# A change to a kernel

A Trainium2 kernel in raw Bass. Each change is traced through the code before it is run; then its result is given, and at the end why.

## The inputs

From the reference program:

~~~python
kernel_name = 'mk_seq_postln_d1_jaxref_r8_39c0b5'
~~~

The reference program's inputs, by name, type and shape:

~~~text
L0_attn_x: float32 [1, 2048, 128]
L0_attn_W_dq: float32 [64, 128]
L0_attn_W_uq: float32 [128, 64]
L0_attn_W_dkv: float32 [64, 128]
L0_attn_W_uk: float32 [128, 64]
L0_attn_W_uv: float32 [128, 64]
L0_attn_W_o: float32 [128, 128]
L0_ffn_w_router: float32 [128, 8]
L0_ffn_wi: float32 [8, 128, 512]
L0_ffn_wo: float32 [8, 512, 128]
~~~

## The kernel

This version passes the check below. Parts that the changes do not touch are left out, as marked.

~~~python
from contextlib import ExitStack
import numpy as np
import concourse.bass as bass
from concourse import mybir
P = 128
T, C = 2048, 128
HEADS, HD = 16, 8
LAT = 64
QUERIES = 512
SUPERS = T // QUERIES
TILES = T // P
QT = QUERIES // P
HG = 4
GROUPS = HEADS // HG
UNITS = SUPERS * GROUPS
PARTS = 3
STORES = (PARTS + 2, PARTS)
MROW = 126
VC = HD + 1
PRING = 6
AHEAD = 2
LAG = 2
BIG = -1e38
EXPERTS, FF, CAP = 8, 512, 80
MOE_GROUPS = 2
MT = TILES // MOE_GROUPS
SLOTS = EXPERTS * CAP
ZERO_ROW = SLOTS
TRASH = SLOTS + 1
IN_ROWS = TRASH + 2 * MT * P
FC = FF // P
ST = SLOTS // P
EPS = 1e-5
F32, BF16, U32 = mybir.dt.float32, mybir.dt.bfloat16, mybir.dt.uint32
ALU = mybir.AluOpType
ACT = mybir.ActivationFunctionType
AX = mybir.AxisListType
def super_of(u):
    return u // GROUPS
def unit_steps(u):
    return QT * (super_of(u) + 1)
STEPS = [(u, j) for u in range(UNITS) for j in range(unit_steps(u))]
FIRST = [sum(unit_steps(v) for v in range(u)) for u in range(UNITS + 1)]
NSTEP = len(STEPS)
def first_query(u, j):
    return P * max(0, j - QT * super_of(u))
def is_diagonal(u, j):
    return j >= QT * super_of(u)
def max_items(u):
    return [(qt, h, c) for qt in range(QT) for h in range(HG) for c in range(super_of(u) + 1)]
ITEMS_BEFORE = [0]
for _u in range(UNITS):
    ITEMS_BEFORE.append(ITEMS_BEFORE[-1] + len(max_items(_u)))
def woven():
    out = [[[], [], [], []] for _ in STEPS]
    for u in range(UNITS - AHEAD):
        n, gaps = ITEMS_BEFORE[u + AHEAD + 1] - ITEMS_BEFORE[u + AHEAD], 4 * (unit_steps(u) - 1)
        for i in range(n):
            gap = i * gaps // n
            out[FIRST[u] + gap // 4][gap % 4].append(ITEMS_BEFORE[u + AHEAD] + i)
    return out
WOVEN = woven()
ALL_ITEMS = [(u, *it) for u in range(UNITS) for it in max_items(u)]
# ... lines 64 to 85 left out
        for half in range(2):
# ... lines 87 to 89 left out
SCHEDULE = schedule()
LAST = max(x[0] for x in SCHEDULE)
TASKS = [[x[1:] for x in SCHEDULE if x[0] == b] for b in range(LAST + 1)]
ORDERED = [x for b in TASKS for x in b]
CONSUMER = {"max_turn": "vector", "y_turn": "vector", "x1_turn": "scalar", "logits": "vector", "count": "vector",
            "in_turn": "scalar", "expert_h": "scalar", "expert_o": "vector"}
TURNS = [x for x in ORDERED if x[0] in CONSUMER]
TURN = {x: n for n, x in enumerate(TURNS)}
TAIL_TURN = sum(1 for b in TASKS[:NSTEP + LAG] for x in b if x[0] in CONSUMER)
TAIL_BANKS = (7, 0, 1, 2, 3, 4, 5)
def bank_of(n):
    return 7 if n < TAIL_TURN else TAIL_BANKS[(n - TAIL_TURN) % len(TAIL_BANKS)]
def emptied(n):
    return sum(1 for m in range(n + 1) if CONSUMER[TURNS[m][0]] == CONSUMER[TURNS[n][0]])
def norm_count(key):
    return [x[1] for x in ORDERED if x[0] == "norm_ln"].index(key) + 1
def program(nc, x_d, wdq_d, wuq_d, wdkv_d, wuk_d, wuv_d, wo_d, router_d, wi_d, wo2_d, out_d):
    ctx = ExitStack()
    with ctx:
        def sb(name, shape, dt=F32):
            return ctx.enter_context(nc.sbuf_tensor(name, shape, dt))
        def sem(name):
            return ctx.enter_context(nc.semaphore(name))
        parts_d = [nc.dram_tensor(f"parts_{n}", (HEADS, STORES[i] * HD, T), BF16, kind="Internal").ap() for i, n in enumerate("kq")]
        exp_in_d = [nc.dram_tensor(f"exp_in_{g}", (IN_ROWS, C), F32, kind="Internal").ap() for g in range(MOE_GROUPS)]
        exp_out_d = [nc.dram_tensor(f"exp_out_{g}", (SLOTS + 1, C), F32, kind="Internal").ap() for g in range(MOE_GROUPS)]
        kT = sb("kT", [P, HEADS, T], BF16)
        qT = [sb(f"qT{i}", [P, HEADS, QUERIES], BF16) for i in range(2)]
        v = sb("v", [P, TILES, HEADS, VC])
        probs = [sb(f"probs{i}", [P, 2, QUERIES]) for i in range(PRING)]
        x = sb("x", [P, TILES, C])
        x1 = sb("x1", [P, TILES, C])
        yT = [sb(f"yT{g}", [P, QUERIES]) for g in range(GROUPS)]
        wi = sb("wi", [P, EXPERTS, FF])
        wo2 = sb("wo2", [P, EXPERTS, FC, C])
        xT = wo2[:, :, :, :].rearrange("p e f c -> p (e f c)")[:, 0:T]
        wi_flat = wi[:, :, :].rearrange("p e f -> p (e f)")
        rest = [wi_flat[:, i * QUERIES:(i + 1) * QUERIES] for i in range(2)]
        split = [wi_flat[:, 1024 + i * 768:1024 + (i + 1) * 768].bitcast(BF16).rearrange("p (a t) -> p a t", a=PARTS)
                 for i in range(2)]
        router = sb("router", [C, EXPERTS])
        small = wo2[:, :, :, :].rearrange("p e f c -> p (e f c)")[:, T:2 * T]
        def early(i, rows, cols):
            return small[0:rows, i * C:i * C + cols]
        wdq, wuq, wdkv, wuk = early(0, LAT, C), early(1, C, LAT), early(2, LAT, C), early(3, C, LAT)
        wuv, wo, wuqT, woT = early(4, C, LAT), early(5, C, C), early(6, LAT, C), early(7, C, C)
        uq_uk, keffT, veff = early(8, LAT, LAT), early(9, LAT, C), early(10, LAT, C)
        qw, kw, vw = early(11, C, C), early(12, C, C), early(13, C, C)
        ident = sb("ident", [P, P])
        ident16 = sb("ident16", [P, P], BF16)
        ones16 = sb("ones16", [P, P], BF16)
        tri16 = sb("tri16", [P, P], BF16)
        later16 = sb("later16", [P, P], BF16)
        causal = sb("causal", [P, QUERIES])
        iota_e = sb("iota_e", [P, EXPERTS])
        trash1 = sb("trash1", [P, 2 * MT])
        unused = [sb(f"unused{i}", [P, QUERIES], BF16) for i in range(2)]
# ... lines 147 to 178 left out
        hT = [sb(f"hT{i}", [P, FC, CAP]) for i in range(2)]
        back2 = sb("back2", [P, MT, C])
        ein = back2[:, 0:ST, :]
        scT = [ctx.enter_context(nc.psum_tensor(f"scT{i}", [P, 2, QUERIES], F32)) for i in range(2)]
        sc = [ctx.enter_context(nc.psum_tensor(f"sc{i}", [P, QUERIES], F32)) for i in range(2)]
        acc = ctx.enter_context(nc.psum_tensor("acc", [P, QUERIES], F32))
        ms = ctx.enter_context(nc.psum_tensor("ms", [P, QUERIES], F32))
        BANKS = [scT[0][:, 0, :], scT[0][:, 1, :], scT[1][:, 0, :], scT[1][:, 1, :], sc[0][:, :], sc[1][:, :], acc[:, :], ms[:, :]]
        s_w = sem("s_w")
        s_router = sem("s_router")
        s_x = [sem(f"s_x{i}") for i in range(SUPERS)]
        s_ffw = sem("s_ffw")
        s_const = sem("s_const")
        s_const_v = sem("s_const_v")
        s_rows = sem("s_rows")
        w_made = sem("w_made")
        w_kept = sem("w_kept")
        xT_made = sem("xT_made")
        xT_kept = sem("xT_kept")
        kq_made = sem("kq_made")
        kq_hi = sem("kq_hi")
        kq_r1 = sem("kq_r1")
        kq_mid = sem("kq_mid")
        kq_lo = sem("kq_lo")
        parts_out = [sem(f"parts_out{i}") for i in range(2)]
        v_made = sem("v_made")
        v_kept = sem("v_kept")
        kq_in = [sem(f"kq_in{i}") for i in range(SUPERS)]
        sc_made = sem("sc_made")
        sc_used = sem("sc_used")
# ... lines 209 to 211 left out
        scT_made = sem("scT_made")
        exp_done = sem("exp_done")
        pv_done = sem("pv_done")
# ... lines 215 to 233 left out
        def turn_bank(task):
            return BANKS[bank_of(TURN[task])]
        def take_bank(eng, task):
            n = TURN[task]
            before = [m for m in range(n) if bank_of(m) == bank_of(n)]
            if before:
                eng.wait_ge(empty[CONSUMER[TURNS[before[-1]][0]]], emptied(before[-1]))
        def token_rows(d, a, b):
            return d[a * P:b * P, :].rearrange("(n p) c -> p n c", p=P)
        block = ctx.enter_context(nc.Block())
        @block.sync
        def _(sp):
            sp.dma_start(x[:, 0:QT, :], token_rows(x_d, 0, QT)).then_inc(s_x[0], 16)
            for dst, src in ((wuq, wuq_d), (wuk, wuk_d), (wo, wo_d), (wdq, wdq_d), (wuv, wuv_d), (wdkv, wdkv_d)):
                sp.dma_start(dst, src).then_inc(s_w, 16)
            for i in range(1, SUPERS):
                sp.dma_start(x[:, i * QT:(i + 1) * QT, :], token_rows(x_d, i * QT, (i + 1) * QT)).then_inc(s_x[i], 16)
            sp.dma_start(router[:, :], router_d).then_inc(s_router, 16)
            sp.wait_ge(s_const, 3)
            for g in range(MOE_GROUPS):
                sp.dma_start(exp_in_d[g][0:SLOTS, :].rearrange("(n p) c -> p n c", p=P),
                             causal[:, 0:C].unsqueeze(1).to_broadcast([P, ST, C])).then_inc(cleared, 16)
                sp.dma_start(exp_out_d[g][ZERO_ROW:ZERO_ROW + 1, :], causal[0:1, 0:C]).then_inc(cleared, 16)
            def store_part(i, n, part):
                for copy in range(part, PARTS + 2 * (n == 0), PARTS):
                    sp.dma_start(parts_d[n][:, copy * HD:(copy + 1) * HD, i * QUERIES:(i + 1) * QUERIES],
                                 split[n][:, part, :]).then_inc(parts_out[n], 16)
            def load_products(n, a, b, done):
                rows = PARTS * HD
                for turn in range(PARTS):
                    first = turn * HD if n == 0 else 0
                    dst = kT[:, :, a * QUERIES:b * QUERIES] if n == 0 else qT[a % 2][:, :, :]
                    sp.dma_start(dst[turn * rows:(turn + 1) * rows, :, :],
                                 parts_d[n][:, first:first + rows, a * QUERIES:b * QUERIES].rearrange("h r t -> r h t")
                                 ).then_inc(done, 16)
            for i in range(SUPERS):
                for part, ready in enumerate((kq_hi, kq_mid, kq_lo)):
                    for n in range(2):
                        sp.wait_ge(ready, 2 * i + n + 1)
                        store_part(i, n, part)
                if i == 0:
                    for n in range(2):
                        sp.wait_ge(s_rows, n + 1)
                        sp.wait_ge(parts_out[n], 16 * STORES[n])
                        load_products(n, 0, 1, kq_in[0])
                if i == 1:
                    sp.wait_ge(s_rows, 3)
                    sp.wait_ge(parts_out[1], 16 * STORES[1] * 2)
                    load_products(1, 1, 2, kq_in[1])
            sp.wait_ge(s_rows, 6)
            sp.wait_ge(parts_out[0], 16 * STORES[0] * SUPERS)
            for i in range(1, SUPERS):
                load_products(0, i, i + 1, kq_in[i])
            sp.wait_ge(parts_out[1], 16 * STORES[1] * SUPERS)
            sp.wait_ge(v_made, SUPERS)
            sp.dma_start(wi[:, :, :], wi_d.rearrange("e h f -> h e f")).then_inc(s_ffw, 16)
            sp.dma_start(wo2[:, :, :, :], wo2_d.rearrange("e (f p) h -> p e f h", p=P)).then_inc(s_ffw, 16)
            def max_to_rows(u):
                sp.wait_ge(maxT_kept, u + 1)
                q, g = qT[super_of(u) % 2], u % GROUPS
                for part in range(2):
                    sp.dma_start(q[MROW + part:MROW + part + 1, g * HG:(g + 1) * HG, :],
                                 maxT[u % 2][part * HG:(part + 1) * HG, :]).then_inc(max_in[u % 2], 16)
            for u in range(AHEAD):
                max_to_rows(u)
            for b in range(LAST + 1):
                for name, arg in TASKS[b]:
                    if name == "max_turn":
                        max_to_rows(arg)
                        if arg in (GROUPS + AHEAD, 2 * GROUPS + AHEAD):
                            s = super_of(arg) + 1
                            sp.wait_ge(scT_made, 2 * FIRST[GROUPS * (s - 1)])
                            load_products(1, s, s + 1, kq_in[s])
                    if name == "expert_o" and arg[1] in (EXPERTS // 2 - 1, EXPERTS - 1):
                        g, e = arg
# ... lines 309 to 343 left out
            def fill_k(i):
                rows = kT[P // 2:P, :, i * QUERIES:(i + 1) * QUERIES].bitcast(U32)
                nc.gpsimd.memset(rows, one_pair).then_inc(s_rows, 1)
# ... lines 347 to 357 left out
            def scatter(g):
                pool.wait_ge(slots_done, g + 1)
                pool.wait_ge(cleared, 16 * 4)
                for n in range(2 * MT):
                    pool.indirect_dma_start(exp_in_d[g][:, :], bass.IndirectOffsetOnAxis(slot_in[:, n:n + 1], 0),
                                            x1[:, g * MT + n % MT, :], None).then_inc(scattered[g], 16)
            def gather(g):
                pool.wait_ge(o_out, 16 * 2 * (g + 1))
                for n in range(2 * MT):
                    dst = x[:, g * MT + n, :] if n < MT else back2[:, n - MT, :]
                    pool.indirect_dma_start(dst, None, exp_out_d[g][:, :],
                                            bass.IndirectOffsetOnAxis(slot_out[:, n:n + 1], 0)).then_inc(gathered[g], 16)
# ... lines 370 to 376 left out
        def _(act):
            nc.scalar.preload_act_table_set("natural_log_exp_and_others")
            for i in range(SUPERS):
                for n in range(2):
                    k = 2 * i + n
                    act.wait_ge(kq_made, k + 1)
                    if i >= 1:
                        act.wait_ge(parts_out[n], 16 * STORES[n] * i)
                    nc.scalar.activation(split[n][:, 0, :], sc[n][:, :], ACT.Copy).then_inc(kq_hi, 1)
                    act.wait_ge(kq_r1, k + 1)
                    nc.scalar.activation(split[n][:, 1, :], rest[n], ACT.Copy).then_inc(kq_mid, 1)
                act.wait_ge(v_made, i + 1)
                act.wait_ge(s_const_v, 1)
                nc.scalar.activation(v[:, i * QT:(i + 1) * QT, :, 0:HD],
                                     scT[1][:, i % 2, :].rearrange("p (n h d) -> p n h d", n=QT, h=HEADS), ACT.Copy).then_inc(v_kept, 1)
            def exps(b):
                u, j = STEPS[b]
                width = QUERIES - first_query(u, j)
                for half in range(2):
                    n = 2 * b + half
                    act.wait_ge(scT_made, n + 1)
                    if n >= PRING:
                        act.wait_ge(pv_done, (n - PRING) // 2 + 1)
                    nc.scalar.activation(probs[n % PRING][:, :, 0:width], scT[n % 2][:, :, 0:width], ACT.Exp).then_inc(exp_done, 1)
            for b in range(LAST + 1):
                if b < NSTEP:
                    exps(b)
                for name, arg in TASKS[b]:
                    if name == "keep_y":
                        act.wait_ge(pv_done, FIRST[arg + 1])
                        if arg >= GROUPS:
                            act.wait_ge(turn_made, TURN[("y_turn", QT * super_of(arg) - 1)] + 1)
                        nc.scalar.activation(yT[arg % GROUPS][:, :], acc[:, :], ACT.Copy).then_inc(y_kept, 1)
                    if name == "norm_ln":
                        k = norm_count(arg)
                        act.wait_ge(var_ready, k)
                        nc.scalar.activation(lnv[:, :], var[:, :], ACT.Ln).then_inc(rs_ready, 1)
                        act.wait_ge(rs_ready, 2 * k - 1)
                        nc.scalar.activation(rs0[:, :], lnv[:, :], ACT.Exp, scale=-0.5).then_inc(rs_ready, 1)
                    if name == "x1_turn":
                        act.wait_ge(turn_made, TURN[(name, arg)] + 1)
# ... lines 418 to 424 left out
                    if name == "in_turn":
# ... lines 426 to 428 left out
                        nc.scalar.activation(einT[:, arg[1] * QUERIES:arg[1] * QUERIES + n], turn_bank((name, arg))[:, 0:n],
                                             ACT.Copy).then_inc(empty["scalar"], 1)
                    if name == "expert_h":
                        act.wait_ge(turn_made, TURN[(name, arg)] + 1)
                        if arg[0] * EXPERTS + arg[1] >= 2:
                            e = arg[0] * EXPERTS + arg[1] - 2
                            act.wait_ge(turn_made, TURN[("expert_o", (e // EXPERTS, e % EXPERTS))] + 1)
                        nc.scalar.activation(hT[arg[1] % 2][:, :, :], turn_bank((name, arg))[:, 0:FC * CAP].rearrange("p (f t) -> p f t", f=FC),
                                             ACT.Relu).then_inc(empty["scalar"], 1)
        @block.vector
        def _(dve):
            made = [0]
            def link(ins):
                made[0] += 1
                ins.then_inc(chain, 1)
                dve.wait_ge(chain, made[0])
            nc.vector.memset(v[:, :, :, HD:VC], 1.0).then_inc(s_const_v, 1)
            dve.wait_ge(w_made, 1)
            nc.vector.tensor_copy(wuqT, sc[0][0:LAT, 0:C]).then_inc(w_kept, 1)
            nc.vector.tensor_copy(woT, sc[0][:, C:2 * C]).then_inc(w_kept, 1)
            nc.vector.tensor_copy(uq_uk, sc[1][0:LAT, 0:LAT]).then_inc(w_kept, 1)
            dve.wait_ge(w_made, 2)
            nc.vector.tensor_scalar(qw, acc[:, 0:C], float(HD) ** -0.5, None, ALU.mult).then_inc(w_kept, 1)
            nc.vector.tensor_copy(keffT, ms[0:LAT, 0:C]).then_inc(w_kept, 1)
            nc.vector.tensor_copy(veff, ms[0:LAT, C:2 * C]).then_inc(w_kept, 1)
            dve.wait_ge(w_made, 3)
            nc.vector.tensor_copy(kw, scT[1][:, 1, 0:C]).then_inc(w_kept, 1)
            nc.vector.tensor_copy(vw, scT[1][:, 1, C:2 * C]).then_inc(w_kept, 1)
            nc.vector.memset(acc[:, :], 0.0).then_inc(s_const_v, 1)
            for i in range(SUPERS):
                dve.wait_ge(xT_made, i + 1)
                nc.vector.tensor_copy(xT[:, i * QUERIES:(i + 1) * QUERIES], scT[0][:, i % 2, :]).then_inc(xT_kept, 1)
                if i == 0:
                    continue
                for n in range(2):
                    k = 2 * (i - 1) + n
                    dve.wait_ge(kq_hi, k + 1)
                    if k >= 2:
                        dve.wait_ge(kq_mid, k - 1)
                    nc.vector.tensor_tensor(rest[n], sc[n][:, :], split[n][:, 0, :], ALU.subtract).then_inc(kq_r1, 1)
                for n in range(2):
                    k = 2 * (i - 1) + n
                    dve.wait_ge(kq_r1, k + 1)
                    dve.wait_ge(kq_mid, k + 1)
                    nc.vector.tensor_tensor(split[n][:, 2, :], rest[n], split[n][:, 1, :], ALU.subtract).then_inc(kq_lo, 1)
            for n in range(2):
                k = 2 * (SUPERS - 1) + n
                dve.wait_ge(kq_hi, k + 1)
                dve.wait_ge(kq_mid, k - 1)
                nc.vector.tensor_tensor(rest[n], sc[n][:, :], split[n][:, 0, :], ALU.subtract).then_inc(kq_r1, 1)
            for n in range(2):
                k = 2 * (SUPERS - 1) + n
                dve.wait_ge(kq_r1, k + 1)
                dve.wait_ge(kq_mid, k + 1)
                nc.vector.tensor_tensor(split[n][:, 2, :], rest[n], split[n][:, 1, :], ALU.subtract).then_inc(kq_lo, 1)
            def row_max(i):
                u, qt, h, c = ALL_ITEMS[i]
                dve.wait_ge(sc_made, i + 1)
                dst = part_max[u % 2][:, qt * HG + h, c:c + 1]
                if c < super_of(u):
                    nc.vector.tensor_reduce(dst, sc[i % 2][:, :], AX.X, ALU.max).then_inc(sc_used, 1)
                else:
                    w = (qt + 1) * P
                    if i >= 2:
                        dve.wait_ge(sc_used, i - 1)
                    nc.vector.tensor_tensor_reduce(unused[i % 2][:, 0:w], sc[i % 2][:, 0:w], causal[:, QUERIES - w:QUERIES], 1.0, 3 * BIG,
                                                   ALU.add, ALU.max, dst).then_inc(sc_used, 1)
            def max_rows(u):
                dve.wait_ge(sc_used, ITEMS_BEFORE[u + 1])
                if u >= 2:
                    if u < 2 + AHEAD:
                        dve.wait_ge(w_made, 4 + u - 2)
                    else:
                        dve.wait_ge(turn_made, TURN[("max_turn", u - 2)] + 1)
                link(nc.vector.tensor_reduce(neg_max[:, :], part_max[u % 2][:, :, 0:super_of(u) + 1], AX.X, ALU.max, negate=True))
                m = max16[u % 2]
                nm = neg_max[:, :].rearrange("p (q h) -> p q h", q=QT)
                link(nc.vector.tensor_copy(m[:, :, 0, :], nm))
                nc.vector.tensor_tensor(m[:, :, 1, :], nm, m[:, :, 0, :], ALU.subtract).then_inc(max_done, 1)
            def keep_maxT(u, bank):
                if u >= 2:
                    dve.wait_ge(max_in[u % 2], 32 * (u // 2))
                return nc.vector.tensor_copy(maxT[u % 2][:, :], bank.bitcast(BF16)[0:2 * HG, 0:QUERIES])
# ... lines 512 to 584 left out
            def combine(g, half):
                dve.wait_ge(gathered[g], 16 * 2 * MT)
                for q in range(QT):
                    i = half * QT + q
                    a, b = x[:, g * MT + i, :], back2[:, i, :]
                    link(nc.vector.scalar_tensor_tensor(a, a, gate[:, 0, i:i + 1], x1[:, g * MT + i, :], ALU.mult, ALU.add))
                    link(nc.vector.scalar_tensor_tensor(a, b, gate[:, 1, i:i + 1], a, ALU.mult, ALU.add))
                    link(nc.vector.bn_stats(stats[:, q, :], a))
                    link(nc.vector.bn_aggr(mv[:, q, :], stats[:, q, :]))
# ... lines 594 to 632 left out
        def _(pe):
# ... lines 634 to 636 left out
            nc.tensor.transpose(sc[0][:, C:2 * C], wo, ident[:, :])
            nc.tensor.matmul(sc[1][0:LAT, 0:LAT], wuq, wuk, start=True, stop=True).then_inc(w_made, 1)
            def turn_x(i):
                pe.wait_ge(s_x[i], 16)
                if i >= 2:
                    pe.wait_ge(xT_kept, i - 1)
                for q in range(QT):
                    ins = nc.tensor.transpose(scT[0][:, i % 2, q * P:(q + 1) * P], x[:, i * QT + q, :], ident[:, :])
                ins.then_inc(xT_made, 1)
            turn_x(0)
            pe.wait_ge(w_kept, 3)
            nc.tensor.matmul(acc[:, 0:C], wdq, wuqT, start=True, stop=True)
            nc.tensor.matmul(ms[0:LAT, 0:C], uq_uk, wdq, start=True, stop=True)
            nc.tensor.matmul(ms[0:LAT, C:2 * C], wuv, woT, start=True, stop=True).then_inc(w_made, 1)
            turn_x(1)
            pe.wait_ge(w_kept, 6)
            nc.tensor.matmul(scT[1][:, 1, 0:C], wdkv, keffT, start=True, stop=True)
            nc.tensor.matmul(scT[1][:, 1, C:2 * C], wdkv, veff, start=True, stop=True).then_inc(w_made, 1)
            pe.wait_ge(w_kept, 8)
            for i in range(SUPERS):
                pe.wait_ge(xT_kept, i + 1)
                xt = xT[:, i * QUERIES:(i + 1) * QUERIES]
                for n, w in enumerate((kw, qw)):
                    if i >= 1:
                        pe.wait_ge(kq_r1, 2 * (i - 1) + n + 1)
                    nc.tensor.matmul(sc[n][:, :], w, xt, start=True, stop=True).then_inc(kq_made, 1)
                if i >= 2:
                    pe.wait_ge(v_kept, i - 1)
                for q in range(QT):
                    ins = nc.tensor.matmul(scT[1][:, i % 2, q * P:(q + 1) * P], xT[:, (i * QT + q) * P:(i * QT + q + 1) * P], vw,
                                           start=True, stop=True)
                ins.then_inc(v_made, 1)
                if i + 2 < SUPERS:
                    turn_x(i + 2)
            def scores_for_max(i):
                u, qt, h, c = ALL_ITEMS[i]
                s, head = super_of(u), u % GROUPS * HG + h
                if (i == ITEMS_BEFORE[u]) and u % GROUPS == 0:
                    pe.wait_ge(kq_in[s], 16 * 2 * PARTS)
                if i >= 2:
                    pe.wait_ge(sc_used, i - 1)
                w = QUERIES if c < s else (qt + 1) * P
                nc.tensor.matmul(sc[i % 2][:, 0:w], qT[s % 2][0:MROW, head, qt * P:(qt + 1) * P],
                                 kT[0:MROW, head, c * QUERIES:c * QUERIES + w], start=True, stop=True).then_inc(sc_made, 1)
            def turn_max(u, bank):
                pe.wait_ge(max_done, u + 1)
                for q in range(QT):
                    ins = nc.tensor.transpose(bank.bitcast(BF16)[0:2 * HG, q * P:(q + 1) * P],
                                              max16[u % 2][:, q, :, :].rearrange("p a h -> p (a h)"), ident16[:, :])
                return ins
            def scores(b, half):
                u, j = STEPS[b]
                s, off = super_of(u), first_query(u, j)
                if j == 0 and half == 0:
                    pe.wait_ge(max_in[u % 2], 32 * (u // 2 + 1))
                n = 2 * b + half
                if n >= 2:
                    pe.wait_ge(exp_done, n - 1)
                for k in range(2):
                    head = u % GROUPS * HG + 2 * half + k
                    ins = nc.tensor.matmul(scT[n % 2][:, k, 0:QUERIES - off], kT[:, head, j * P:(j + 1) * P],
                                           qT[s % 2][:, head, off:QUERIES], start=True, stop=True, skip_group_check=True)
                    if is_diagonal(u, j):
                        ins = nc.tensor.matmul(scT[n % 2][:, k, 0:P], ident16[:, :], later16[:, :], start=False, stop=True,
                                               skip_group_check=True)
                ins.then_inc(scT_made, 1)
            def attn_v(b):
                u, j = STEPS[b]
                off = first_query(u, j)
                pe.wait_ge(exp_done, 2 * b + 2)
                if j == 0 and u:
                    pe.wait_ge(y_kept, u)
                for h in range(HG):
                    head = u % GROUPS * HG + h
                    ins = nc.tensor.matmul(acc[32 * h:32 * h + VC, off:QUERIES], v[:, j, head, :],
                                           probs[(2 * b + h // 2) % PRING][:, h % 2, 0:QUERIES - off],
                                           start=(j == 0), stop=(j == unit_steps(u) - 1), skip_group_check=True)
                ins.then_inc(pv_done, 1)
            pe.wait_ge(kq_r1, 2 * SUPERS)
            pe.wait_ge(s_const, 9)
            for u in range(AHEAD):
                for i in range(ITEMS_BEFORE[u], ITEMS_BEFORE[u + 1]):
                    scores_for_max(i)
                if u:
                    pe.wait_ge(maxT_kept, u)
                turn_max(u, ms[:, :]).then_inc(w_made, 1)
            pe.wait_ge(v_kept, SUPERS)
            pe.wait_ge(s_const_v, 2)
            pe.wait_ge(maxT_kept, AHEAD)
            def task(name, arg):
                t = (name, arg)
                if name not in CONSUMER:
                    return
                take_bank(pe, t)
                bank = turn_bank(t)
                if name == "max_turn":
                    ins = turn_max(arg, bank)
                if name == "y_turn":
                    s, q = divmod(arg, QT)
                    pe.wait_ge(y_kept, GROUPS * (s + 1))
                    for g in range(GROUPS):
                        ins = nc.tensor.transpose(bank[:, g * P:(g + 1) * P], yT[g][:, q * P:(q + 1) * P], ident[:, :])
                if name == "x1_turn":
                    pe.wait_ge(x1_done, arg + 1)
                    for q in range(QT):
                        ins = nc.tensor.transpose(bank[:, q * P:(q + 1) * P], x1[:, arg * QT + q, :], ident[:, :])
                if name == "logits":
                    pe.wait_ge(empty["scalar"], emptied(TURN[("x1_turn", arg)]))
                    pe.wait_ge(s_router, 16)
                    for q in range(QT):
                        ins = nc.tensor.matmul(bank[:, q * EXPERTS:(q + 1) * EXPERTS], x1T[:, q * P:(q + 1) * P], router[:, :],
                                               start=True, stop=True)
                if name == "count":
                    pe.wait_ge(mask_done, arg + 1)
                    n = 2 * MT
                    counts = bank[:, 0:n * EXPERTS].rearrange("p (n e) -> p n e", e=EXPERTS)
                    nc.tensor.matmul(counts, tri16[:, :], mask16[:, :, :], start=True, stop=False, skip_group_check=True)
                    for i in range(n - 1):
                        ins = nc.tensor.matmul(counts[:, i + 1:n, :], ones16[:, :], mask16[:, i:i + 1, :].to_broadcast([P, n - 1 - i, EXPERTS]),
                                               start=False, stop=(i == n - 2), skip_group_check=True)
                if name == "in_turn":
                    g, part = arg
                    pe.wait_ge(ein_in, 16 * (g + 1))
                    for i in range((QT, 1)[part]):
                        ins = nc.tensor.transpose(bank[:, i * P:(i + 1) * P], ein[:, part * QT + i, :], ident[:, :])
                if name == "expert_h":
                    g, e = arg
                    pe.wait_ge(empty["scalar"], emptied(TURN[("in_turn", (g, 1))]))
                    pe.wait_ge(s_ffw, 32)
                    for f in range(FC):
                        ins = nc.tensor.matmul(bank[:, f * CAP:(f + 1) * CAP], wi[:, e, f * P:(f + 1) * P],
                                               einT[:, e * CAP:(e + 1) * CAP], start=True, stop=True)
                if name == "expert_o":
                    g, e = arg
                    pe.wait_ge(empty["scalar"], emptied(TURN[("expert_h", arg)]))
                    for f in range(FC):
                        ins = nc.tensor.matmul(bank[0:CAP, 0:C], hT[e % 2][:, f, :], wo2[:, e, f, :], start=(f == 0), stop=(f == FC - 1))
                ins.then_inc(turn_made, 1)
            for b in range(LAST + 1):
                gaps = WOVEN[b] if b < NSTEP else ((), (), (), ())
                for gap in range(4):
                    for i in gaps[gap]:
                        scores_for_max(i)
                    if gap < 2 and b < NSTEP:
                        scores(b, gap)
                    if gap == 2 and LAG <= b < NSTEP + LAG:
                        attn_v(b - LAG)
                if b == NSTEP + LAG:
                    pe.wait_ge(exp_done, 2 * NSTEP)
                for t in TASKS[b]:
                    task(*t)
NAMES = ["L0_attn_x", "L0_attn_W_dq", "L0_attn_W_uq", "L0_attn_W_dkv", "L0_attn_W_uk", "L0_attn_W_uv", "L0_attn_W_o",
         "L0_ffn_w_router", "L0_ffn_wi", "L0_ffn_wo"]
def kernel(**inputs):
# ... lines 791 to 794 left out
    for name in NAMES:
# ... lines 796 to 799 left out
        args.append(nc.dram_tensor(f"in_{name}", a.shape, mybir.dt.from_np(a.dtype), kind="ExternalInput").ap())
    out = nc.dram_tensor("out_y", (T, C), F32, kind="ExternalOutput").ap()
# ... lines 802 to 805 left out
~~~

## The check

Each version is built for the chip and then run in the instruction-level simulator with its race detector on. The run must end, and the outputs must be finite and agree with the reference within bounds. A version can fail by a data race, a semaphore race, a deadlock, NaN or inf, wrong values, a read of memory that it has not written, or a refusal by the build. The simulator fills memory that was never written with NaN and refuses most reads of bytes that still belong to an earlier tile. The race detector takes semaphore waits and drains, with what follows from them, as order. Queue order serves between TensorE's matmuls and transposes, except in the row-tile case below; on another engine it does not order a compute instruction's write after an earlier compute instruction's read, whatever the distance. It also counts as data races, when nothing orders them, two engines on one PSUM bank and 32-partition quadrant, reads included; two matmuls from different row tiles of one tiling mode into one bank and quadrant; and two Pool instructions in which different Q7 cores both read or both write the same 16 partitions, the cores being counted from each operand's start partition. A wait on an engine's compute instruction covers its earlier compute instructions. Most reads of SBUF or PSUM bytes last written under another tensor's name are refused, padding included.

## Change 1, to the kernel above

~~~diff
--- before.py
+++ after.py
@@ -14,10 +14,12 @@
 GROUPS = HEADS // HG
 UNITS = SUPERS * GROUPS
 PARTS = 3
-STORES = (PARTS + 2, PARTS)
+COPIES = (PARTS + 2, PARTS)
+STORES = (2, 1)
 MROW = 126
 VC = HD + 1
-PRING = 6
+PRING = 12
+SRING = 3
 AHEAD = 2
 LAG = 2
 BIG = -1e38
@@ -110,13 +112,13 @@
             return ctx.enter_context(nc.sbuf_tensor(name, shape, dt))
         def sem(name):
             return ctx.enter_context(nc.semaphore(name))
-        parts_d = [nc.dram_tensor(f"parts_{n}", (HEADS, STORES[i] * HD, T), BF16, kind="Internal").ap() for i, n in enumerate("kq")]
+        parts_d = [nc.dram_tensor(f"parts_{n}", (COPIES[i], C, T), BF16, kind="Internal").ap() for i, n in enumerate("kq")]
         exp_in_d = [nc.dram_tensor(f"exp_in_{g}", (IN_ROWS, C), F32, kind="Internal").ap() for g in range(MOE_GROUPS)]
         exp_out_d = [nc.dram_tensor(f"exp_out_{g}", (SLOTS + 1, C), F32, kind="Internal").ap() for g in range(MOE_GROUPS)]
         kT = sb("kT", [P, HEADS, T], BF16)
         qT = [sb(f"qT{i}", [P, HEADS, QUERIES], BF16) for i in range(2)]
         v = sb("v", [P, TILES, HEADS, VC])
-        probs = [sb(f"probs{i}", [P, 2, QUERIES]) for i in range(PRING)]
+        probs = [sb(f"probs{i}", [P, QUERIES]) for i in range(PRING)]
         x = sb("x", [P, TILES, C])
         x1 = sb("x1", [P, TILES, C])
         yT = [sb(f"yT{g}", [P, QUERIES]) for g in range(GROUPS)]
@@ -126,7 +128,7 @@
         wi_flat = wi[:, :, :].rearrange("p e f -> p (e f)")
         rest = [wi_flat[:, i * QUERIES:(i + 1) * QUERIES] for i in range(2)]
         split = [wi_flat[:, 1024 + i * 768:1024 + (i + 1) * 768].bitcast(BF16).rearrange("p (a t) -> p a t", a=PARTS)
-                 for i in range(2)]
+                 for i in range(4)]
         router = sb("router", [C, EXPERTS])
         small = wo2[:, :, :, :].rearrange("p e f c -> p (e f c)")[:, T:2 * T]
         def early(i, rows, cols):
@@ -179,11 +181,11 @@
         hT = [sb(f"hT{i}", [P, FC, CAP]) for i in range(2)]
         back2 = sb("back2", [P, MT, C])
         ein = back2[:, 0:ST, :]
-        scT = [ctx.enter_context(nc.psum_tensor(f"scT{i}", [P, 2, QUERIES], F32)) for i in range(2)]
-        sc = [ctx.enter_context(nc.psum_tensor(f"sc{i}", [P, QUERIES], F32)) for i in range(2)]
+        scT = [ctx.enter_context(nc.psum_tensor(f"scT{i}", [P, QUERIES], F32)) for i in range(SRING)]
+        sc = [ctx.enter_context(nc.psum_tensor(f"sc{i}", [P, QUERIES], F32)) for i in range(SRING)]
         acc = ctx.enter_context(nc.psum_tensor("acc", [P, QUERIES], F32))
         ms = ctx.enter_context(nc.psum_tensor("ms", [P, QUERIES], F32))
-        BANKS = [scT[0][:, 0, :], scT[0][:, 1, :], scT[1][:, 0, :], scT[1][:, 1, :], sc[0][:, :], sc[1][:, :], acc[:, :], ms[:, :]]
+        BANKS = [t[:, :] for t in (*scT, *sc, acc, ms)]
         s_w = sem("s_w")
         s_router = sem("s_router")
         s_x = [sem(f"s_x{i}") for i in range(SUPERS)]
@@ -200,7 +202,7 @@
         kq_r1 = sem("kq_r1")
         kq_mid = sem("kq_mid")
         kq_lo = sem("kq_lo")
-        parts_out = [sem(f"parts_out{i}") for i in range(2)]
+        parts_out = [sem(f"parts_out{i}") for i in range(4)]
         v_made = sem("v_made")
         v_kept = sem("v_kept")
         kq_in = [sem(f"kq_in{i}") for i in range(SUPERS)]
@@ -238,6 +240,8 @@
             before = [m for m in range(n) if bank_of(m) == bank_of(n)]
             if before:
                 eng.wait_ge(empty[CONSUMER[TURNS[before[-1]][0]]], emptied(before[-1]))
+        def xv(i):
+            return (scT[2], sc[2])[i % 2]
         def token_rows(d, a, b):
             return d[a * P:b * P, :].rearrange("(n p) c -> p n c", p=P)
         block = ctx.enter_context(nc.Block())
@@ -254,55 +258,54 @@
                 sp.dma_start(exp_in_d[g][0:SLOTS, :].rearrange("(n p) c -> p n c", p=P),
                              causal[:, 0:C].unsqueeze(1).to_broadcast([P, ST, C])).then_inc(cleared, 16)
                 sp.dma_start(exp_out_d[g][ZERO_ROW:ZERO_ROW + 1, :], causal[0:1, 0:C]).then_inc(cleared, 16)
-            def store_part(i, n, part):
-                for copy in range(part, PARTS + 2 * (n == 0), PARTS):
-                    sp.dma_start(parts_d[n][:, copy * HD:(copy + 1) * HD, i * QUERIES:(i + 1) * QUERIES],
-                                 split[n][:, part, :]).then_inc(parts_out[n], 16)
+            def store_parts(i, n):
+                sp.wait_ge(kq_mid, 2 * i + n + 1)
+                sp.wait_ge(kq_lo, 2 * i + n + 1)
+                for first in range(0, COPIES[n], PARTS):
+                    count = min(PARTS, COPIES[n] - first)
+                    sp.dma_start(parts_d[n].rearrange("b c t -> c b t")[:, first:first + count, i * QUERIES:(i + 1) * QUERIES],
+                                 split[2 * (i % 2) + n][:, 0:count, :]).then_inc(parts_out[2 * (i % 2) + n], 16)
             def load_products(n, a, b, done):
                 rows = PARTS * HD
+                all_rows = parts_d[n].rearrange("b (d h) t -> (b d) h t", h=HEADS)
+                dst = kT[:, :, a * QUERIES:b * QUERIES] if n == 0 else qT[a % 2][:, :, :]
                 for turn in range(PARTS):
                     first = turn * HD if n == 0 else 0
-                    dst = kT[:, :, a * QUERIES:b * QUERIES] if n == 0 else qT[a % 2][:, :, :]
                     sp.dma_start(dst[turn * rows:(turn + 1) * rows, :, :],
-                                 parts_d[n][:, first:first + rows, a * QUERIES:b * QUERIES].rearrange("h r t -> r h t")
-                                 ).then_inc(done, 16)
-            for i in range(SUPERS):
-                for part, ready in enumerate((kq_hi, kq_mid, kq_lo)):
-                    for n in range(2):
-                        sp.wait_ge(ready, 2 * i + n + 1)
-                        store_part(i, n, part)
-                if i == 0:
-                    for n in range(2):
-                        sp.wait_ge(s_rows, n + 1)
-                        sp.wait_ge(parts_out[n], 16 * STORES[n])
-                        load_products(n, 0, 1, kq_in[0])
-                if i == 1:
-                    sp.wait_ge(s_rows, 3)
-                    sp.wait_ge(parts_out[1], 16 * STORES[1] * 2)
-                    load_products(1, 1, 2, kq_in[1])
-            sp.wait_ge(s_rows, 6)
-            sp.wait_ge(parts_out[0], 16 * STORES[0] * SUPERS)
-            for i in range(1, SUPERS):
-                load_products(0, i, i + 1, kq_in[i])
-            sp.wait_ge(parts_out[1], 16 * STORES[1] * SUPERS)
-            sp.wait_ge(v_made, SUPERS)
-            sp.dma_start(wi[:, :, :], wi_d.rearrange("e h f -> h e f")).then_inc(s_ffw, 16)
-            sp.dma_start(wo2[:, :, :, :], wo2_d.rearrange("e (f p) h -> p e f h", p=P)).then_inc(s_ffw, 16)
+                                 all_rows[first:first + rows, :, a * QUERIES:b * QUERIES]).then_inc(done, 16)
             def max_to_rows(u):
                 sp.wait_ge(maxT_kept, u + 1)
                 q, g = qT[super_of(u) % 2], u % GROUPS
                 for part in range(2):
                     sp.dma_start(q[MROW + part:MROW + part + 1, g * HG:(g + 1) * HG, :],
                                  maxT[u % 2][part * HG:(part + 1) * HG, :]).then_inc(max_in[u % 2], 16)
+            for i in range(SUPERS):
+                for n in range(2):
+                    store_parts(i, n)
+                if i < 2:
+                    for n in range(2):
+                        sp.wait_ge(s_rows, (1, 4)[i] if n == 0 else (2, 3)[i])
+                        sp.wait_ge(parts_out[2 * i + n], 16 * STORES[n])
+                        load_products(n, i, i + 1, kq_in[i])
             for u in range(AHEAD):
                 max_to_rows(u)
+            sp.wait_ge(s_rows, 6)
+            for i in range(2, SUPERS):
+                sp.wait_ge(parts_out[2 * (i % 2)], 16 * STORES[0] * 2)
+                load_products(0, i, i + 1, kq_in[i])
             for b in range(LAST + 1):
+                if b == FIRST[GROUPS]:
+                    for i in range(2):
+                        sp.wait_ge(parts_out[2 * i + 1], 16 * STORES[1] * 2)
+                    sp.wait_ge(v_made, SUPERS)
+                    sp.dma_start(wi[:, :, :], wi_d.rearrange("e h f -> h e f")).then_inc(s_ffw, 16)
+                    sp.dma_start(wo2[:, :, :, :], wo2_d.rearrange("e (f p) h -> p e f h", p=P)).then_inc(s_ffw, 16)
                 for name, arg in TASKS[b]:
                     if name == "max_turn":
                         max_to_rows(arg)
                         if arg in (GROUPS + AHEAD, 2 * GROUPS + AHEAD):
                             s = super_of(arg) + 1
-                            sp.wait_ge(scT_made, 2 * FIRST[GROUPS * (s - 1)])
+                            sp.wait_ge(scT_made, HG * FIRST[GROUPS * (s - 1)])
                             load_products(1, s, s + 1, kq_in[s])
                     if name == "expert_o" and arg[1] in (EXPERTS // 2 - 1, EXPERTS - 1):
                         g, e = arg
@@ -380,24 +383,25 @@
                 for n in range(2):
                     k = 2 * i + n
                     act.wait_ge(kq_made, k + 1)
-                    if i >= 1:
-                        act.wait_ge(parts_out[n], 16 * STORES[n] * i)
-                    nc.scalar.activation(split[n][:, 0, :], sc[n][:, :], ACT.Copy).then_inc(kq_hi, 1)
+                    if i >= 2:
+                        act.wait_ge(parts_out[2 * (i % 2) + n], 16 * STORES[n])
+                    nc.scalar.activation(split[2 * (i % 2) + n][:, 0, :], sc[n][:, :], ACT.Copy).then_inc(kq_hi, 1)
+                for n in range(2):
+                    k = 2 * i + n
                     act.wait_ge(kq_r1, k + 1)
-                    nc.scalar.activation(split[n][:, 1, :], rest[n], ACT.Copy).then_inc(kq_mid, 1)
+                    nc.scalar.activation(split[2 * (i % 2) + n][:, 1, :], rest[n], ACT.Copy).then_inc(kq_mid, 1)
                 act.wait_ge(v_made, i + 1)
                 act.wait_ge(s_const_v, 1)
                 nc.scalar.activation(v[:, i * QT:(i + 1) * QT, :, 0:HD],
-                                     scT[1][:, i % 2, :].rearrange("p (n h d) -> p n h d", n=QT, h=HEADS), ACT.Copy).then_inc(v_kept, 1)
+                                     xv(i)[:, :].rearrange("p (n h d) -> p n h d", n=QT, h=HEADS), ACT.Copy).then_inc(v_kept, 1)
             def exps(b):
                 u, j = STEPS[b]
                 width = QUERIES - first_query(u, j)
-                for half in range(2):
-                    n = 2 * b + half
+                for n in range(HG * b, HG * b + HG):
                     act.wait_ge(scT_made, n + 1)
                     if n >= PRING:
-                        act.wait_ge(pv_done, (n - PRING) // 2 + 1)
-                    nc.scalar.activation(probs[n % PRING][:, :, 0:width], scT[n % 2][:, :, 0:width], ACT.Exp).then_inc(exp_done, 1)
+                        act.wait_ge(pv_done, (n - PRING) // HG + 1)
+                    nc.scalar.activation(probs[n % PRING][:, 0:width], scT[n % SRING][:, 0:width], ACT.Exp).then_inc(exp_done, 1)
             for b in range(LAST + 1):
                 if b < NSTEP:
                     exps(b)
@@ -443,55 +447,47 @@
                 ins.then_inc(chain, 1)
                 dve.wait_ge(chain, made[0])
             nc.vector.memset(v[:, :, :, HD:VC], 1.0).then_inc(s_const_v, 1)
+            def by_value(w):
+                return w.rearrange("p (h d) -> p d h", d=HD)
             dve.wait_ge(w_made, 1)
             nc.vector.tensor_copy(wuqT, sc[0][0:LAT, 0:C]).then_inc(w_kept, 1)
             nc.vector.tensor_copy(woT, sc[0][:, C:2 * C]).then_inc(w_kept, 1)
             nc.vector.tensor_copy(uq_uk, sc[1][0:LAT, 0:LAT]).then_inc(w_kept, 1)
             dve.wait_ge(w_made, 2)
-            nc.vector.tensor_scalar(qw, acc[:, 0:C], float(HD) ** -0.5, None, ALU.mult).then_inc(w_kept, 1)
+            nc.vector.tensor_scalar(qw.rearrange("p (d h) -> p d h", h=HEADS), by_value(acc[:, 0:C]), float(HD) ** -0.5, None, ALU.mult).then_inc(w_kept, 1)
             nc.vector.tensor_copy(keffT, ms[0:LAT, 0:C]).then_inc(w_kept, 1)
             nc.vector.tensor_copy(veff, ms[0:LAT, C:2 * C]).then_inc(w_kept, 1)
             dve.wait_ge(w_made, 3)
-            nc.vector.tensor_copy(kw, scT[1][:, 1, 0:C]).then_inc(w_kept, 1)
-            nc.vector.tensor_copy(vw, scT[1][:, 1, C:2 * C]).then_inc(w_kept, 1)
+            nc.vector.tensor_copy(kw.rearrange("p (d h) -> p d h", h=HEADS), by_value(sc[2][:, 0:C])).then_inc(w_kept, 1)
+            nc.vector.tensor_copy(vw, sc[2][:, C:2 * C]).then_inc(w_kept, 1)
             nc.vector.memset(acc[:, :], 0.0).then_inc(s_const_v, 1)
+            def keep_xT(i):
+                dve.wait_ge(xT_made, i + 1)
+                nc.vector.tensor_copy(xT[:, i * QUERIES:(i + 1) * QUERIES], scT[i % 2][:, :]).then_inc(xT_kept, 1)
+            keep_xT(0)
             for i in range(SUPERS):
-                dve.wait_ge(xT_made, i + 1)
-                nc.vector.tensor_copy(xT[:, i * QUERIES:(i + 1) * QUERIES], scT[0][:, i % 2, :]).then_inc(xT_kept, 1)
-                if i == 0:
-                    continue
+                if i + 1 < SUPERS:
+                    keep_xT(i + 1)
+                parts = split[2 * (i % 2):2 * (i % 2) + 2]
                 for n in range(2):
-                    k = 2 * (i - 1) + n
-                    dve.wait_ge(kq_hi, k + 1)
-                    if k >= 2:
-                        dve.wait_ge(kq_mid, k - 1)
-                    nc.vector.tensor_tensor(rest[n], sc[n][:, :], split[n][:, 0, :], ALU.subtract).then_inc(kq_r1, 1)
+                    dve.wait_ge(kq_hi, 2 * i + n + 1)
+                    if i:
+                        dve.wait_ge(kq_lo, 2 * (i - 1) + n + 1)
+                    nc.vector.tensor_tensor(rest[n], sc[n][:, :], parts[n][:, 0, :], ALU.subtract).then_inc(kq_r1, 1)
                 for n in range(2):
-                    k = 2 * (i - 1) + n
-                    dve.wait_ge(kq_r1, k + 1)
-                    dve.wait_ge(kq_mid, k + 1)
-                    nc.vector.tensor_tensor(split[n][:, 2, :], rest[n], split[n][:, 1, :], ALU.subtract).then_inc(kq_lo, 1)
-            for n in range(2):
-                k = 2 * (SUPERS - 1) + n
-                dve.wait_ge(kq_hi, k + 1)
-                dve.wait_ge(kq_mid, k - 1)
-                nc.vector.tensor_tensor(rest[n], sc[n][:, :], split[n][:, 0, :], ALU.subtract).then_inc(kq_r1, 1)
-            for n in range(2):
-                k = 2 * (SUPERS - 1) + n
-                dve.wait_ge(kq_r1, k + 1)
-                dve.wait_ge(kq_mid, k + 1)
-                nc.vector.tensor_tensor(split[n][:, 2, :], rest[n], split[n][:, 1, :], ALU.subtract).then_inc(kq_lo, 1)
+                    dve.wait_ge(kq_mid, 2 * i + n + 1)
+                    nc.vector.tensor_tensor(parts[n][:, 2, :], rest[n], parts[n][:, 1, :], ALU.subtract).then_inc(kq_lo, 1)
             def row_max(i):
                 u, qt, h, c = ALL_ITEMS[i]
                 dve.wait_ge(sc_made, i + 1)
                 dst = part_max[u % 2][:, qt * HG + h, c:c + 1]
                 if c < super_of(u):
-                    nc.vector.tensor_reduce(dst, sc[i % 2][:, :], AX.X, ALU.max).then_inc(sc_used, 1)
+                    nc.vector.tensor_reduce(dst, sc[i % SRING][:, :], AX.X, ALU.max).then_inc(sc_used, 1)
                 else:
                     w = (qt + 1) * P
                     if i >= 2:
                         dve.wait_ge(sc_used, i - 1)
-                    nc.vector.tensor_tensor_reduce(unused[i % 2][:, 0:w], sc[i % 2][:, 0:w], causal[:, QUERIES - w:QUERIES], 1.0, 3 * BIG,
+                    nc.vector.tensor_tensor_reduce(unused[i % 2][:, 0:w], sc[i % SRING][:, 0:w], causal[:, QUERIES - w:QUERIES], 1.0, 3 * BIG,
                                                    ALU.add, ALU.max, dst).then_inc(sc_used, 1)
             def max_rows(u):
                 dve.wait_ge(sc_used, ITEMS_BEFORE[u + 1])
@@ -641,7 +637,7 @@
                 if i >= 2:
                     pe.wait_ge(xT_kept, i - 1)
                 for q in range(QT):
-                    ins = nc.tensor.transpose(scT[0][:, i % 2, q * P:(q + 1) * P], x[:, i * QT + q, :], ident[:, :])
+                    ins = nc.tensor.transpose(scT[i % 2][:, q * P:(q + 1) * P], x[:, i * QT + q, :], ident[:, :])
                 ins.then_inc(xT_made, 1)
             turn_x(0)
             pe.wait_ge(w_kept, 3)
@@ -650,8 +646,8 @@
             nc.tensor.matmul(ms[0:LAT, C:2 * C], wuv, woT, start=True, stop=True).then_inc(w_made, 1)
             turn_x(1)
             pe.wait_ge(w_kept, 6)
-            nc.tensor.matmul(scT[1][:, 1, 0:C], wdkv, keffT, start=True, stop=True)
-            nc.tensor.matmul(scT[1][:, 1, C:2 * C], wdkv, veff, start=True, stop=True).then_inc(w_made, 1)
+            nc.tensor.matmul(sc[2][:, 0:C], wdkv, keffT, start=True, stop=True)
+            nc.tensor.matmul(sc[2][:, C:2 * C], wdkv, veff, start=True, stop=True).then_inc(w_made, 1)
             pe.wait_ge(w_kept, 8)
             for i in range(SUPERS):
                 pe.wait_ge(xT_kept, i + 1)
@@ -663,7 +659,7 @@
                 if i >= 2:
                     pe.wait_ge(v_kept, i - 1)
                 for q in range(QT):
-                    ins = nc.tensor.matmul(scT[1][:, i % 2, q * P:(q + 1) * P], xT[:, (i * QT + q) * P:(i * QT + q + 1) * P], vw,
+                    ins = nc.tensor.matmul(xv(i)[:, q * P:(q + 1) * P], xT[:, (i * QT + q) * P:(i * QT + q + 1) * P], vw,
                                            start=True, stop=True)
                 ins.then_inc(v_made, 1)
                 if i + 2 < SUPERS:
@@ -673,10 +669,10 @@
                 s, head = super_of(u), u % GROUPS * HG + h
                 if (i == ITEMS_BEFORE[u]) and u % GROUPS == 0:
                     pe.wait_ge(kq_in[s], 16 * 2 * PARTS)
-                if i >= 2:
-                    pe.wait_ge(sc_used, i - 1)
+                if i >= SRING:
+                    pe.wait_ge(sc_used, i - SRING + 1)
                 w = QUERIES if c < s else (qt + 1) * P
-                nc.tensor.matmul(sc[i % 2][:, 0:w], qT[s % 2][0:MROW, head, qt * P:(qt + 1) * P],
+                nc.tensor.matmul(sc[i % SRING][:, 0:w], qT[s % 2][0:MROW, head, qt * P:(qt + 1) * P],
                                  kT[0:MROW, head, c * QUERIES:c * QUERIES + w], start=True, stop=True).then_inc(sc_made, 1)
             def turn_max(u, bank):
                 pe.wait_ge(max_done, u + 1)
@@ -684,35 +680,35 @@
                     ins = nc.tensor.transpose(bank.bitcast(BF16)[0:2 * HG, q * P:(q + 1) * P],
                                               max16[u % 2][:, q, :, :].rearrange("p a h -> p (a h)"), ident16[:, :])
                 return ins
-            def scores(b, half):
+            def scores(b, h):
                 u, j = STEPS[b]
                 s, off = super_of(u), first_query(u, j)
-                if j == 0 and half == 0:
+                if j == 0 and h == 0:
                     pe.wait_ge(max_in[u % 2], 32 * (u // 2 + 1))
-                n = 2 * b + half
-                if n >= 2:
-                    pe.wait_ge(exp_done, n - 1)
-                for k in range(2):
-                    head = u % GROUPS * HG + 2 * half + k
-                    ins = nc.tensor.matmul(scT[n % 2][:, k, 0:QUERIES - off], kT[:, head, j * P:(j + 1) * P],
-                                           qT[s % 2][:, head, off:QUERIES], start=True, stop=True, skip_group_check=True)
-                    if is_diagonal(u, j):
-                        ins = nc.tensor.matmul(scT[n % 2][:, k, 0:P], ident16[:, :], later16[:, :], start=False, stop=True,
-                                               skip_group_check=True)
+                n = HG * b + h
+                if n >= SRING:
+                    pe.wait_ge(exp_done, n - SRING + 1)
+                head = u % GROUPS * HG + h
+                ins = nc.tensor.matmul(scT[n % SRING][:, 0:QUERIES - off], kT[:, head, j * P:(j + 1) * P],
+                                       qT[s % 2][:, head, off:QUERIES], start=True, stop=True, skip_group_check=True)
+                if is_diagonal(u, j):
+                    ins = nc.tensor.matmul(scT[n % SRING][:, 0:P], ident16[:, :], later16[:, :], start=False, stop=True,
+                                           skip_group_check=True)
                 ins.then_inc(scT_made, 1)
             def attn_v(b):
                 u, j = STEPS[b]
                 off = first_query(u, j)
-                pe.wait_ge(exp_done, 2 * b + 2)
+                pe.wait_ge(exp_done, HG * (b + 1))
                 if j == 0 and u:
                     pe.wait_ge(y_kept, u)
                 for h in range(HG):
                     head = u % GROUPS * HG + h
                     ins = nc.tensor.matmul(acc[32 * h:32 * h + VC, off:QUERIES], v[:, j, head, :],
-                                           probs[(2 * b + h // 2) % PRING][:, h % 2, 0:QUERIES - off],
+                                           probs[(HG * b + h) % PRING][:, 0:QUERIES - off],
                                            start=(j == 0), stop=(j == unit_steps(u) - 1), skip_group_check=True)
                 ins.then_inc(pv_done, 1)
             pe.wait_ge(kq_r1, 2 * SUPERS)
+            pe.wait_ge(v_kept, SUPERS)
             pe.wait_ge(s_const, 9)
             for u in range(AHEAD):
                 for i in range(ITEMS_BEFORE[u], ITEMS_BEFORE[u + 1]):
@@ -777,12 +773,12 @@
                 for gap in range(4):
                     for i in gaps[gap]:
                         scores_for_max(i)
-                    if gap < 2 and b < NSTEP:
+                    if b < NSTEP:
                         scores(b, gap)
-                    if gap == 2 and LAG <= b < NSTEP + LAG:
-                        attn_v(b - LAG)
+                if LAG <= b < NSTEP + LAG:
+                    attn_v(b - LAG)
                 if b == NSTEP + LAG:
-                    pe.wait_ge(exp_done, 2 * NSTEP)
+                    pe.wait_ge(exp_done, HG * NSTEP)
                 for t in TASKS[b]:
                     task(*t)
 NAMES = ["L0_attn_x", "L0_attn_W_dq", "L0_attn_W_uq", "L0_attn_W_dkv", "L0_attn_W_uk", "L0_attn_W_uv", "L0_attn_W_o",
~~~

### Trace

1. The hunks in order.
- `COPIES = (5, 3)`, `STORES = (2, 1)`, `PRING = 12`, `SRING = 3`.
- `parts_d` becomes (copies, C, T); each `probs` halves to [P, 512]; `split` has 4 entries.
- PSUM: `scT` ×3, `sc` ×3, `acc`, `ms`; `BANKS` is rebuilt; `parts_out` ×4; `xv(i)` is new.
- Sync queue: `store_parts`, a new `load_products`, first-two-super loads inside the loop, `max_to_rows` moved ahead of later K loads, weight loads moved to `b == FIRST[GROUPS]`.
- Scalar queue: both `kq_hi` before both `kq_mid`; `exps` makes four activations per step.
- Vector queue: weights permuted by `by_value`; residual loops merged; `row_max` uses `SRING`.
- Tensor queue: new banks, rings of 3, an early `v_kept` wait, one score per gap, `attn_v` after all gaps.

2. Space. `probs` was 6×4096 bytes, now 12×2048, so nothing grows. `split[3]` ends at 1024+4·768 = 4096 fp32, exactly the `EXPERTS*FF` of `wi`. PSUM is 3+3+1+1 = 8 banks; `bank_of` 7 is still `ms`, and tail banks 0 to 5 exclude `acc`.

3. Does the layout still give the same products? `qw` column d·16+h receives source column h·8+d through `by_value`, and `kw` likewise, so projection partitions are (d h). `store_parts` for K writes copies 0,1,2 from parts 0,1,2, then copies 3,4 from `split[...][:, 0:2]`. That is 0,1,2,0,1, as the old `range(part, 5, 3)` made. In `load_products`, "(b d)" merges because the b stride 128·T is 8 times the d stride 16·T. Turn 1 starts at row 8: copies 1,2,3 = parts 1,2,0. Source and destination are both [24, 16, 512]. `vw` is not permuted and `xv(i)` is still read as "(n h d)". Products match.

4. Startup banks. `turn_x(i)` writes `scT[i % 2]` after `xT_kept >= i - 1`, which covers the copy of i-2. `kw` and `vw` come from `sc[2]`, read before `w_kept` 8, and the tensor queue waits for 8 before any `xv(1)` matmul there. For i=2, `xv` is `scT[2]`, last read for i=0, closed by `v_kept >= 1`; for i=3, `v_kept >= 2`. Entering the max stage, `sc[2]` could still be under the Scalar copy for i=3: the added `pe.wait_ge(v_kept, SUPERS)` closes it. `sc[0]` and `sc[1]` close through `kq_r1` 8, each r1 having waited on `kq_hi`.

5. Merged residual loop, trip i=0: Scalar emits hi 1, hi 2; Vector writes both `rest`, r1 = 1, 2; Scalar emits mid 1, 2; Vector emits lo 1, 2. The removed `kq_r1` wait before lo was a same-engine read-after-write, and the Trainium skill's VectorE page says the DRAIN does not make that safe. Here `kq_mid` k+1 follows Scalar's `act.wait_ge(kq_r1, k + 1)`, so the order survives. Trip i=1: overwriting `rest[n]` waits `kq_lo` n+1, which itself waited on `kq_mid`, so both readers are done. Trip i=3 is alike with `kq_lo` 5 and 6.

6. Can startup deadlock? Vector's `keep_xT(i+1)` precedes r1(i). For i=1 it needs `turn_x(2)`, issued at the end of tensor trip 0; for i=2, `turn_x(3)`, issued after trip 1, which needs only r1 of trip 0. Scalar trip 2 needs `parts_out[0]` 32, from Sync's i=0 stores, which need mid and lo of trip 0. No cycle.

7. Split reuse and counts. `parts_out[0]` receives 2 DMAs for i=0 (32). Stores for i=2 come after mid and lo of trip 2, which follow Scalar's wait for 32, so later increments cannot meet that wait. For Q, 16 then 32. Sync's load waits are 32 and 16 for i<2, then 64 for K at i=2 and 3. The DMA page of the Trainium skill says only the full increment means landed; each wait is a full count.

8. `s_rows` values: K0=1, Q0=2, Q1=3 as before; K1 now waits for 4. `fill_k` shows the increment, but its call order falls in omitted lines 347 to 357. The old waits fix 1 to 3, leaving K1 to K3 for 4 to 6; that K1 is fourth is not printed. The printed lines contradict nothing.

9. Moved Sync work. `max_to_rows(0)` and `(1)` need maxima of super 0 only, hence `kq_in[0]` = 96, already loaded, so waiting there before K2 and K3 closes no loop. `kq_in[1]` gets its six loads in the i=1 trip. K2 and K3 go out before the task loop; unit 8 items begin at unit 6's steps. The Q reload for super 2 follows max_turn 6, whose items are woven at steps from `FIRST[4]` = 16; the `parts_out[1]`, `parts_out[3]` = 32 waits sit at the start of b=16. `scT_made` 4·16 = 64 covers every score of units 0 to 3 on `qT[0]`.

10. Does the `wi`/`wo2` load overwrite live bytes? K stores waited at 64, Q at 32, `rest` readers through `kq_lo` 8, `xT` and the small weights through `v_made` 4. All closed.

11. Score rings. n=3 waits `exp_done` 1, freeing `scT[0]`; in general n-2 completions cover item n-3. Max item i waits `sc_used` i-2, covering i-3. Exp n=12 (b=3) waits `pv_done` 1, which frees probs 0 to 3, from `attn_v(0)` at b=2. n=15 waits 1 also, n=16 waits 2. `attn_v(b)` waits 4(b+1), all four heads.

12. Could moving `attn_v` after gap 3 hang? At PE step b, score 4b+3 waits exp 4b, which waits `pv_done` b-2, that is `attn_v(b-3)`, issued one step earlier. At a unit start, `y_kept` needs `keep_y`, after `pv_done` of the prior unit at step b-1; Scalar can run exps(b) without `attn_v(b-2)`. Max items of gaps 2 and 3 need only row maxima. The `schedule` body is omitted, but this requirement on it is unchanged.

13. Tail: `exp_done` HG·NSTEP frees banks 0 to 2; banks 3 to 5 are freed since the last max_turn waited `max_done`, after all `sc_used`.

14. No fault was found. The riskiest new access is the max matmul into `sc[2]` after the V projection's last use, closed by `pe.wait_ge(v_kept, SUPERS)`; the residual doubt is the omitted order of fills behind `s_rows` 4. The forecast is that the version passes.

Verdict before the run: it passes the check (chance of passing: 86 in 100).

### Result

The version passed the check.

## Why change 1 passed

A near version failed with a data race:

~~~text
PsumBankConflict: PSUM bank conflict (core 0): Activation READ(sc2) and the earlier PE WRITE(sc2) both use PSUM bank 5, partitions 0-31, and nothing orders them: the earlier instruction is PE instruction #51 and engine Activation is only synchronized with PE instructions through #48.
Prior Instruction I-5041 :  PE Matmult out=[dt.float32@sc2_set:[[512, 128], [1, 128]]] in=[dt.bfloat16@kT_set+4096:[[32768, 126], [1, 128]], dt.bfloat16@qT0_set+1024:[[8192, 126], [1, 128]]] start_tensor_calc=True stop_tensor_calc=True tile_size=(128, 128) tile_position=(0, 0)  update:S[sc_made]++1
[cut]
~~~

From that version to this one (the hunks that bear on the fault; 9 others are left out):

~~~diff
--- before.py
+++ after.py
@@ -715,4 +709,5 @@
                 ins.then_inc(pv_done, 1)
             pe.wait_ge(kq_r1, 2 * SUPERS)
+            pe.wait_ge(v_kept, SUPERS)
             pe.wait_ge(s_const, 9)
             for u in range(AHEAD):
~~~

The easiest place to break is `sc[2]`. It holds the last V projection, since `xv(3)` returns `sc[2]`, and it is also the third buffer of the max-score ring. Scalar copies it to `v` only after both `kq_mid` copies of the last trip. `pe.wait_ge(kq_r1, 2 * SUPERS)` proves that Scalar passed its last `kq_hi`, not that this copy ran. Item 2 gets no ring wait, because `if i >= SRING` is false, and `kq_in[0]` concerns only the first super. What closes it is the added `pe.wait_ge(v_kept, SUPERS)` before the first `scores_for_max`.

The near version lacked that line there; its `v_kept` wait stood only after the max loop. Its message names a PE write of `sc2` reading `kT` at +4096 and `qT0` at +1024, which is head 2, item 2, against an Activation read of `sc2`. By the code that read is the copy for i=3, as `kq_r1` 8 already orders the copy for i=1. The deciding rule, two engines on one bank and quadrant without order, comes from the message and the Trainium skill's PSUM page. On a chip the matmul could also overwrite V before it is copied (not run). In the kernel before the change V used `scT[1]`, apart from `sc`.

The trace in hindsight. The forecast was right. Step 4 decided it: it saw that `sc[2]` could still be under the Scalar copy for i=3 and closed it with the added `v_kept` wait, the line the near version lacked. Recounted: exp n=12 waits `pv_done` 1 and n=16 waits 2; `kq_lo` 5 and 6 at i=3; `split[3]` ends at 4096; 4·16 = 64 for `scT_made`. Step 8 rested on left-out lines for `s_rows` 4 meaning K1; the pass settles that for the simulator. Step 12 leaned on the omitted `schedule`, and the run ended without a hang.

To carry over. When a PSUM ring grows into a bank that an earlier phase also uses, check that the first write of each new slot, which skips the ring's own wait, waits on the earlier phase's last reader and not merely on a sibling bank's semaphore.
